# A change to a kernel

A Trainium2 kernel in raw Bass. Each change is traced through the code before it is run; then its result is given, and at the end why.

## The inputs

The reference program's inputs, by name, type and shape:

~~~text
L0_attn_x: float32 [4, 1024, 128]
L0_attn_W_in: float32 [128, 512]
L0_attn_conv_w: float32 [256, 4]
L0_attn_conv_b: float32 [256]
L0_attn_W_xproj: float32 [256, 40]
L0_attn_W_dt: float32 [8, 256]
L0_attn_b_dt: float32 [256]
L0_attn_A_log: float32 [256, 16]
L0_attn_D: float32 [256]
L0_attn_W_out: float32 [256, 128]
L0_ffn_wg: float32 [128, 8]
L0_ffn_w1: float32 [8, 128, 512]
L0_ffn_b1: float32 [8, 512]
L0_ffn_w2: float32 [8, 512, 128]
L0_ffn_b2: float32 [8, 128]
L1_attn_Wq: float32 [128, 128]
L1_attn_Wk: float32 [128, 128]
L1_attn_Wv: float32 [128, 128]
L1_attn_Wo: float32 [128, 128]
L1_attn_Wf1: float32 [128, 8]
L1_attn_Wf2: float32 [8, 128]
L1_attn_Wg1: float32 [128, 8]
L1_attn_Wg2: float32 [8, 128]
L1_attn_norm_weight: float32 [128]
L1_ffn_phi_w: float32 [2048, 128]
L1_ffn_phi_b: float32 [2048]
L1_ffn_expert_w: float32 [64, 128, 128]
L1_ffn_expert_b: float32 [64, 128]
~~~

## The kernel

This version passes the check below. Parts that the changes do not touch are left out, as marked.

~~~python
from contextlib import ExitStack
import numpy as np
import concourse.bass as bass
from concourse import mybir
F32 = mybir.dt.float32
BF16 = mybir.dt.bfloat16
U32 = mybir.dt.uint32
ALU = mybir.AluOpType
ACT = mybir.ActivationFunctionType
AX = mybir.AxisListType.X
P = 128
CHUNK = 512
EPS = 1e-5
LOWEST = -3.0e38
BATCH, TIME, D = 4, 1024, 128
TOKENS = BATCH * TIME
TILES = TOKENS // P
PER_BATCH = TIME // P
HALVES = TIME // CHUNK
CHUNKS = TOKENS // CHUNK
# ... lines 21 to 23 left out
CAP = K * (TOKENS // E)
SLOTS = E * CAP
ROW = D + 1
EC = CAP // CHUNK
FAR = float(1 << 20)
# ... lines 29 to 35 stand in the diff
ST = SOFT // P
EPT = P // PSLOT
NH = NEXP // 2
UNITS = 2 * TILES
# ... lines 40 to 42 left out
GROUP = 4
PUT = 8
ENGINES = 5
KEPT = (0, 2)
# ... lines 47 to 53 stand in the diff
NB = 4
ROUTES = ((0, 1), (1, 3), (3, 5), (5, 7), (7, 8))
R = len(ROUTES) + 1
# ... lines 57 to 66 left out
def build(nc, a, out, disp, ytok, bvals, vrows, lrows):
    with ExitStack() as ctx:
        def sb(name, shape, dt=F32):
            return ctx.enter_context(nc.sbuf_tensor(name, shape, dt))
        sems = {}
        def sem(name):
            if name not in sems:
                sems[name] = ctx.enter_context(nc.semaphore(name))
            return sems[name]
        def ds(start, size):
            return bass.ds(start, size)
# ... lines 78 to 85 left out
        loads = [[], []]
# ... lines 87 to 91 left out
        ident = resident("ident", [P, P], a["k_ident"])
# ... lines 93 to 97 left out
        W_in = resident("W_in", [P, 2 * DI], a["L0_attn_W_in"])
        conv_w = resident("conv_w", [P, DT, DCONV], a["L0_attn_conv_w"].rearrange("(k p) n -> p k n", p=P))
        conv_b = resident("conv_b", [P, DT], a["h_conv_b"])
        W_x = resident("W_x", [P, DT, RANK + 2 * DS], a["L0_attn_W_xproj"].rearrange("(k p) n -> p k n", p=P))
        W_dt = resident("W_dt", [P, DI], a["h_W_dt"])
        A_log = resident("A_log", [P, DT, DS], a["L0_attn_A_log"].rearrange("(k p) n -> p k n", p=P))
        D_skip = resident("D_skip", [P, DT], a["h_D"])
        W_out = resident("W_out", [P, DT, D], a["L0_attn_W_out"].rearrange("(k p) n -> p k n", p=P))
        phiT = sb("c_phiT", [P, SOFT])
# ... lines 107 to 111 left out
        Wo = resident("Wo", [P, D], a["L1_attn_Wo"])
        Wfg1 = resident("Wfg1", [P, P], a["h_Wfg1"])
        Wfg2 = resident("Wfg2", [P, 2, D], a["h_Wfg2"])
# ... lines 115 to 127 stand in the diff
        ln_s = sb("ln_s", [P, 9, TILES])
        stage = sb("stage", [P, HALVES, CHUNK])
        ARENA = 120 * 256
        arena = sb("arena", [P, ARENA])
        class Cut:
            def __init__(self):
                self.at = 0
            def __call__(self, shape, dt=F32):
                n = int(np.prod(shape))
# ... lines 137 to 147 left out
                    t = t.rearrange("p (a b c) -> p a b c", b=shape[1], c=shape[2])
                return t
        cut = Cut()
# ... lines 151 to 159 stand in the diff
        dtile = cut([EC, PER_CHUNK, ROW])
        dT = stage
        hT = cut([EC, HB, CHUNK])
# ... lines 163 to 178 left out
        cut = Cut()
        dts = cut([BATCH, TIME])
        sp_relu = cut([SP, DT * CHUNK])
        uc = cut([DT, BATCH, TIME])
# ... lines 183 to 196 stand in the diff
        Bs = cut([NB, TIME])
        states = cut([NW - 2, TIME])
        w = [phiT[:, TIME * j:TIME * (j + 1)] for j in range(2)] + [states[:, j, :] for j in range(NW - 2)]
        dlt = [delta, delta2]
        BCf = dts[0:2 * DS, :, :].rearrange("p b t -> p (b t)")
        cut = Cut()
# ... lines 203 to 206 left out
        vb = [cut([TIME]) for _ in range(NB - 1)]
        cut.at = NEXP * D + ST * D
# ... lines 209 to 225 left out
        cut = Cut()
# ... lines 227 to 239 left out
        cut.at = NEXP * D
        Yt = cut([ST, D])
        Lt = [cut([SOFT])]
        cut.at = eb_at
# ... lines 244 to 258 left out
        def pbank(i, n=1):
            return ps[:, i, :] if n == 1 else ps[:, i:i + n, :].rearrange("p a b -> p (a b)")
# ... lines 261 to 277 left out
        def weighed(g):
            return pbank((2, 3, 5, 6)[g % 4])
        def below(i, n):
            return isinstance(i, int) and i < n
# ... lines 282 to 303 left out
        def hold(eng, s, value):
            eng.wait_ge(s, value)
            if not isinstance(value, int):
                eng.nop(nofuse=True)
# ... lines 308 to 326 left out
        def _(sp_):
# ... lines 328 to 330 left out
            def clear_wide(t, name):
                n = 8 * t.shape[1]
                sp_.dma_start(t.rearrange("(p a c) d -> p a (c d)", p=P, c=8),
                              blank[:, 0:n].unsqueeze(1).to_broadcast([P, SLOTS // P // 8, n])).then_inc(sem(name), 16)
# ... lines 335 to 342 left out
            def clear(t, name):
                width = t.shape[1]
                sp_.dma_start(t.rearrange("(p a) d -> p a d", p=P),
                              zero[:, 0:width].unsqueeze(1).to_broadcast([P, SLOTS // P, width])).then_inc(sem(name), 16)
            for dst, src in loads[1]:
                sp_.dma_start(dst, src).then_inc(sem("consts1"), 16)
            def experts(m, k):
# ... lines 350 to 363 left out
                def rows(chunk, c, turned):
                    if not below(turned, 1):
                        sp_.wait_ge(sem("d_T"), turned)
                        sp_.wait_ge(sem("y_at"), turned)
                    sp_.dma_start(dtile[:, c, :, :], dsp[:, ds(chunk, 1), :, :].rearrange("p a j d -> p (a j) d"))\
                        .then_inc(sem(f"d_in{c}"), 16)
                def pair(i, first, last=False):
                    for p in range(2):
                        if not (last and p == 1):
                            for c in range(EC):
                                rows(4 * i + 2 * p + 2 + c, c, 16 * m + 4 * i + 2 * p + c + 1)
                            if not (first and p == 0):
# ... lines 376 to 390 left out
                    stage_end(sp_, k + 1)
            experts(0, 0)
            sp_.wait_ge(sem("gated"), CHUNKS)
# ... lines 394 to 405 stand in the diff
                if n in POOL_STATES:
                    i = nth(g, POOL_STATES)
                    if i >= 2:
                        sp_.wait_ge(sem("term_pool"), i - 1)
                    else:
                        sp_.wait_ge(sem("delta"), DT * (CHUNKS - 1 + i))
                    sp_.dma_start(Cs[:, i % 2, :], bvals[DS + n, TIME * b:TIME * (b + 1)].partition_broadcast(P)).then_inc(sem(f"Cs{i % 2}"), 16)
            sp_.wait_ge(sem("scan_sum"), SCANS)
# ... lines 414 to 418 left out
            def soft(s):
                ebs = a["L1_ffn_expert_b"].rearrange("(s j) h -> j s h", j=EPT)
                def expert_weights(i):
# ... lines 422 to 424 left out
                    elif i < ST + EPT:
                        j = i - ST
                        sp_.dma_start(eb[PSLOT * j:PSLOT * (j + 1), :, :], ebs[j].partition_broadcast(PSLOT)).then_inc(sem("we"), 16)
                def load_rows(t):
# ... lines 429 to 431 left out
                    if t >= len(Lt):
                        sp_.wait_ge(sem("turned"), TURNED_STATES + 2 * (TILES * s + t - len(Lt) + 1))
# ... lines 434 to 454 left out
            for b in range(BATCH):
# ... lines 456 to 462 left out
                for v in range(HD):
                    n = HD * b + v
                    if n >= NB:
                        sp_.wait_ge(sem("scan_in"), SCANS + n + 1 - NB)
                    sp_.dma_start(vb[n % NB], rows_by_v[v].unsqueeze(1).to_broadcast([HEADS, HD, TIME]))\
                        .then_inc(sem(f"row_in{n % NB}"), 16)
# ... lines 469 to 484 left out
        def _(pool):
# ... lines 486 to 492 left out
            def experts(m, k):
# ... lines 494 to 505 left out
                def store(i, first, last=False):
                    for r in range(YR):
                        hold(pool, sem("y_out"), done(m, YR * i + r))
                        for j in range(PER_CHUNK):
                            if last and r >= 2 and j:
                                pool.wait_ge(sem("y_out"), done(m, YR * i + r, j))
                            pool.indirect_dma_start(
                                ytok[m], bass.IndirectOffsetOnAxis(ap=y_at[:, PER_CHUNK * r + j:PER_CHUNK * r + j + 1], axis=0),
                                yo[:, r, j, :], None, bounds_check=K * TOKENS - 1, oob_is_err=False)\
# ... lines 515 to 523 left out
            pool.memset(dts[:, :, :], 0.0).then_inc(sem("ones"), 1)
            def step_size(v):
                b, h = v // 2, v % 2
                pool.wait_ge(sem("sp3"), v + 1)
                for d in range(DT):
                    part = slice(CHUNK * d, CHUNK * (d + 1))
                    pool.tensor_tensor(dlt[d][:, b * TIME + CHUNK * h:b * TIME + CHUNK * (h + 1)], sp_relu[:, v % SP, part],
                                       sp_ln[:, v % SP, part], ALU.add).then_inc(sem("delta"), 1)
            def input_term(g):
                b, d, n = unit(g)
                hold(pool, sem("dtu"), g // DS + 1)
                hold(pool, sem(f"row_in{g % NB}"), 16 * (g // NB + 2))
                if g >= NW:
# ... lines 537 to 543 stand in the diff
                i = nth(g, POOL_STATES)
                hold(pool, sem(f"Cs{i % 2}"), 16 * (i // 2 + 1))
                pool.tensor_tensor(w[g % NW], w[g % NW], Cs[:, i % 2, :], ALU.mult).then_inc(sem("term_pool"), 1)
            for v in range(CHUNKS - 1):
# ... lines 548 to 551 left out
            pool.wait_ge(sem("delta"), DT * CHUNKS)
            for g in range(0, SCANS, 2):
                if g + 2 < SCANS:
                    input_term(g + 2)
                if g and (g - 1) % DS in POOL_STATES:
                    output_term(g - 1)
                if g + 2 < SCANS:
                    input_term(g + 3)
            output_term(SCANS - 1)
            pool.drain().then_inc(sem("stage"), 1)
            experts(1, 2)
            def soft(s, k, beside=None):
# ... lines 564 to 590 left out
                for c in range(CHUNKS):
                    if c:
                        pool.wait_ge(sem("mS_ps"), CHUNKS * s + c)
                    pool.tensor_copy(mxW, mxC[0][:, PER_CHUNK * c:PER_CHUNK * (c + 1), :].unsqueeze(2)
                                     .to_broadcast([P, PER_CHUNK, EPT, PSLOT])).then_inc(sem("mxW"), 1)
            soft(0, 3)
            def product(n):
                b, v = n // HD, n % HD
                pool.wait_ge(sem(f"row_in{n % NB}"), 16 * (SCANS // NB + 2 + (TILES + n) // NB))
# ... lines 600 to 603 left out
                if n >= NKV:
                    pool.wait_ge(sem("scan_sum"), SCANS + n + 1 - NKV)
                pool.tensor_tensor(kv[n % NKV], k_s[:, b % 2, :], vb[n % NB], ALU.mult).then_inc(sem("scan_in"), 1)
            def query_term(n):
                if n % HD == 0:
                    pool.wait_ge(sem("kq"), 4 * (n // HD + 1))
                pool.wait_ge(sem("scan"), SCANS + n + 1)
# ... lines 611 to 634 left out
        def _(act):
            chain = Chain(act, "act_chain")
# ... lines 637 to 653 left out
            def ln_copies(n, b, h, bank):
                c = 2 * b + h
                if n in KEPT:
                    hold(act, sem("ln_x"), 8 * n + c + 1)
                    act.activation(XN[:, ds(4 * c, 4), 0:D], stage[:, h, :].rearrange("p (j d) -> p j d", d=D),
                                   ACT.Copy).then_inc(sem("ln_keep"), 1)
                hold(act, sem("ln_T"), 8 * n + c + 1)
                rows = P - 1 if n == 3 else P
                act.activation(XT[0:rows, ds(b, 1), CONV_PAD + CHUNK * h:CONV_PAD + CHUNK * (h + 1)].rearrange("p a t -> p (a t)"),
                               pbank(bank)[0:rows, :], ACT.Copy).then_inc(sem("ln_XT"), 1)
# ... lines 664 to 676 left out
            def first_taps(v, h):
                for d in range(DT):
# ... lines 679 to 681 left out
                    act.activation(cacc[:, d, :], tap(d, h, 0), ACT.Copy, scale=conv_w[:, d, 0:1]).then_inc(sem(f"tap{d}"), 1)
            def experts(m, k):
# ... lines 684 to 690 left out
                if m == 0:
                    act.wait_ge(sem("consts1"), 16 * len(loads[1]))
# ... lines 693 to 699 left out
                def evac_T(v, c):
                    hold(act, sem("d_T"), v + 1)
                    act.activation(dT[:, c, :], pbank(c), ACT.Copy).then_inc(sem("dT"), 1)
# ... lines 703 to 736 left out
            def project(b, first):
                for h in range(HALVES):
                    v = 2 * b + h
                    if not (first and h == 0):
                        copy_u(v, b, h, first)
                        first_taps(v, h)
                    for d in range(DT):
                        hold(act, sem("z_ps"), DT * v + d + 1)
                        act.activation(zs[:, d, ds(b, 1), CHUNK * h:CHUNK * (h + 1)].rearrange("p a t -> p (a t)"),
                                       pbank(2 + d), ACT.Silu).then_inc(sem("zs"), 1)
                    if not (first and h == 0):
                        low_rank(v - 1, b if h else b - 1, 1 - h)
                    for d in range(DT):
                        hold(act, sem(f"conv{d}"), v + 1)
                        act.activation(uc[:, d, ds(b, 1), CHUNK * h:CHUNK * (h + 1)].rearrange("p a t -> p (a t)"), cacc[:, d, :],
# ... lines 752 to 758 stand in the diff
                               pbank(6 + h)[0:LOW, :], ACT.Copy).then_inc(sem("dts"), 1)
            repeat(act, BATCH, project)
            low_rank(CHUNKS - 1, BATCH - 1, 1)
# ... lines 762 to 767 left out
            def decay(g):
# ... lines 769 to 771 left out
                if g % (DT * DS) == 0:
                    act.wait_ge(sem("delta"), DT * 2 * (b + 1))
                act.activation(pbank(4 - 2 * (g % 2), 2), dlt[d][:, TIME * b:TIME * (b + 1)], ACT.Exp, scale=A_neg[:, d, n:n + 1])\
# ... lines 775 to 781 stand in the diff
                    act.wait_ge(sem("yz"), q)
# ... lines 783 to 808 stand in the diff
                    decay(g + 2)
                weigh_turned(g)
                if g % DS == 0 and g:
                    skip(g // DS)
                if g >= DS and g % DS == 4 and g // DS + 1 < GROUPS:
                    step_sizes(g // DS + 1)
                if g + 3 < SCANS:
# ... lines 816 to 823 left out
            def soft(s, k, beside=None, ahead=None):
                base = UNITS * s
                def copy_xt(t, r):
                    if not below(t, 2):
                        hold(act, sem("L"), base + 2 * t - 2)
                    act.activation(xts[:, r, :], XT[:, ds(t // PER_BATCH, 1), ds(CONV_PAD + (P * t) % TIME, P)]
                                   .rearrange("p a t -> p (a t)"), ACT.Copy).then_inc(sem("xts"), 1)
                def copy_xn(t, r):
                    if not below(t, 2):
                        hold(act, sem("slotX"), base + 2 * t - 2)
                    act.activation(xns[:, r, :], XN[:, ds(t, 1), 0:D].rearrange("p a d -> p (a d)"),
                                   ACT.Copy).then_inc(sem("xns"), 1)
                def copy_L(u, r):
# ... lines 837 to 841 left out
                    act.activation(Lc[:, r, :], pbank(2 * (r % 2), 2), ACT.Copy).then_inc(sem("Lc"), 1)
# ... lines 843 to 873 left out
                first = TILES * s
                def slots_root(h):
                    act.wait_ge(sem("slot_v"), 2 * s + h + 1)
                    chain(act.activation(slotB[:, 1024 * h:1024 * (h + 1)], pbank(4 + 2 * h, 2), ACT.Ln, bias=eps[:, :]))
                    act.activation(slotB[:, 1024 * h:1024 * (h + 1)], slotB[:, 1024 * h:1024 * (h + 1)], ACT.Exp,
                                   scale=-0.5).then_inc(sem("slot_r"), 1)
# ... lines 880 to 886 left out
                def exp_T(t, p):
                    v = first + t
                    act.wait_ge(sem("turned"), TURNED_STATES + 2 * v + p + 1)
# ... lines 890 to 895 left out
                def inverse_sum(t):
# ... lines 897 to 900 left out
                    if t >= len(Rz):
                        act.wait_ge(sem("weighed"), TURNED_STATES + v + 1 - len(Rz))
                    act.activation(Rz[t % len(Rz)], lnz, ACT.Exp, scale=-1.0).then_inc(sem("Rz"), 1)
                def copy_maxima(c):
                    act.wait_ge(sem("mS_ps"), CHUNKS * s + c + 1)
                    if c:
                        act.wait_ge(sem("fill"), 2 * (first + PER_CHUNK * c))
                    act.activation(mS, maxima_bank(c), ACT.Copy, scale=-1.0).then_inc(sem("mS"), 1)
# ... lines 909 to 959 left out
                act.activation(Wo[:, :], Wo[:, :], ACT.Copy, scale=norm_w[:, 0:1]).then_inc(sem("Wo_w"), 1)
# ... lines 961 to 971 left out
            def value_rows(x):
                if x >= 2:
                    act.preload_act_table(ACT.Sigmoid)
                for h in range(HALVES):
# ... lines 976 to 978 left out
                    act.activation(v_s[:, x % 2, CHUNK * h:CHUNK * (h + 1)], gla_bank(x, "v", h), ACT.Copy).then_inc(sem("v_s"), 1)
            def low_rows(x):
                for h in range(HALVES):
                    act.wait_ge(sem("low_ps"), 2 * x + h + 1)
                    act.activation(low[:, h, :], gla_bank(x, "low", h), ACT.Copy).then_inc(sem("low"), 1)
# ... lines 984 to 1004 left out
            def forget_bank(b):
                act.wait_ge(sem("fg"), 4 * b + 2)
                if b:
                    act.wait_ge(sem("scan"), SCANS + HD * b)
                else:
                    act.wait_ge(sem("kq"), 2)
                act.activation(pbank(0, 2), f_s, ACT.Copy).then_inc(sem("f_bank"), 1)
            def query_bank(b):
                act.wait_ge(sem("kq"), 4 * (b + 1))
                if b:
                    act.wait_ge(sem("term_dve"), DVE_TERMS + len(BY_DVE) * b)
                act.activation(pbank(2, 2), q_s[:, b % 2, :], ACT.Copy).then_inc(sem("q_bank"), 1)
# ... lines 1017 to 1022 left out
            def root(y):
# ... lines 1024 to 1029 left out
                for h in range(HALVES):
                    act.wait_ge(sem("rms0"), 2 * y + h + 1)
                    act.activation(rms[:, h, :], rms[:, h, :], ACT.Exp, scale=-0.5).then_inc(sem("rms"), 1)
# ... lines 1033 to 1100 left out
            act.wait_ge(sem("scan_in"), SCANS + HD * BATCH)
            soft(1, 5, last_batch, third_batch)
        @block.vector
        def _(dve):
            chain = Chain(dve, "dve_chain")
# ... lines 1106 to 1121 left out
            def ln_apply(n, c, h, tiles=PER_CHUNK):
                v = 8 * n + c
                dve.wait_ge(sem("ln_rstd"), v + 1)
                if not (isinstance(v, int) and v < 2):
                    dve.wait_ge(sem("ln_T"), v - 1)
                    if n in KEPT and not (isinstance(c, int) and c < 2):
                        dve.wait_ge(sem("ln_keep"), 8 * KEPT.index(n) + c - 1)
# ... lines 1129 to 1179 left out
            def number_rows():
                chain(dve.tensor_copy(XN[:, :, D], row_id[:, :]))
# ... lines 1182 to 1187 left out
            for c in range(CHUNKS):
# ... lines 1189 to 1191 left out
                if c == 1:
                    dve.wait_ge(sem("consts0"), 16 * len(loads[0]))
                    chain(dve.tensor_scalar(tri[:, :], tri_f, -1.0, None, ALU.add))
# ... lines 1195 to 1200 left out
                if c in CHOOSE:
                    choose(0, CHOOSE[c])
            ln_apply(0, CHUNKS - 1, 1)
# ... lines 1204 to 1216 stand in the diff
                ok = g64[1].rearrange("p (a b) -> p a b", b=TILES)
                dve.tensor_tensor(d21, g1[1], g1[0], ALU.subtract).then_inc(sem("gates"), 1)
                chain(dve.tensor_scalar(ok, place, CAP + 0.5, None, ALU.is_lt))
                dve.wait_ge(sem("g_exp"), m + 1)
                chain(dve.tensor_scalar(den, e2, 1.0, None, ALU.add))
                chain(dve.reciprocal(gt1, den))
                chain(dve.tensor_tensor(gt2, e2, gt1, ALU.mult))
                for q, g in enumerate((gt1, gt2)):
                    chain(dve.scalar_tensor_tensor(gate[:, q, :], g, 0.5, ok[:, q, :], ALU.mult, ALU.mult))
# ... lines 1226 to 1233 left out
                def places(v, r, loaded, used):
                    rows = dtile[:, r % 2, :, D]
                    dve.wait_ge(sem(f"d_in{r % 2}"), 16 * loaded)
                    if not below(used, 1):
# ... lines 1238 to 1242 left out
                def add_bias(n, r, e):
                    dve.wait_ge(sem("l2"), done(m, n))
                    dve.tensor_tensor(yo[:, r, :, :], pbank(6 + r % 2).rearrange("p (j d) -> p j d", d=D),
                                      b2[:, ds(e, 1), :].to_broadcast([P, PER_CHUNK, D]), ALU.add).then_inc(sem("y_out"), 1)
# ... lines 1247 to 1272 left out
                if m == 0:
                    chain(dve.memset(u_pad[:, :, 0:CONV_PAD], 0.0))
                    dve.nop().then_inc(sem("prepared"), 1)
                for grp in range(TILES // GROUP):
                    dve.wait_ge(sem("y_sum"), 8 * m + grp + 1)
                    xb = X[:, GROUP * grp:GROUP * (grp + 1), :]
                    dve.tensor_tensor(xb, xb, weighed(grp).rearrange("p (j d) -> p j d", d=D), ALU.add)\
# ... lines 1280 to 1284 left out
                        ln_apply(2 * m + 1, grp - 1, (grp - 1) % 2, DVE_SCALES)
                ln_shift(2 * m + 1, CHUNKS - 1)
                ln_apply(2 * m + 1, CHUNKS - 1, 1, DVE_SCALES)
# ... lines 1288 to 1304 stand in the diff
                    for j in range(1, DCONV):
                        for d in range(DT):
# ... lines 1307 to 1314 stand in the diff
                dve.wait_ge(sem("x_ps"), v + 1)
                if v >= SP:
                    dve.wait_ge(sem("delta"), DT * (v + 1 - SP))
                dve.tensor_scalar(sp_relu[:, v % SP, :], x, 0.0, None, ALU.max).then_inc(sem("relu"), 1)
# ... lines 1319 to 1325 stand in the diff
            dve.wait_ge(sem("delta"), DT * (CHUNKS - 2))
            def steps_times_u(q):
                b, d = q // DT, q % DT
                dve.tensor_tensor(dtu[:, q % 2, :], dlt[d][:, TIME * b:TIME * (b + 1)], uc[:, d, b, :], ALU.mult)\
                    .then_inc(sem("dtu"), 1)
            def spread_steps_times_u(q):
                b, d = q // DT, q % DT
                dve.wait_ge(sem("scan_in"), DS * (q - 1))
                dve.wait_ge(sem("scan_fill"), 2 * q - 1)
                dve.tensor_tensor(dtu[:, q % 2, :], pbank(0, 2), uc[:, d, b, :], ALU.mult).then_inc(sem("dtu"), 1)
            def scan(g):
                dve.wait_ge(sem("dA"), g + 1)
                dve.wait_ge(sem("scan_in"), g + 1)
                dve.tensor_tensor_scan(w[g % NW], pbank(4 - 2 * (g % 2), 2), w[g % NW], 0.0, ALU.mult, ALU.add)\
                    .then_inc(sem("scan"), 1)
            def output_term(g):
                dve.wait_ge(sem("scan"), g + 1)
                dve.wait_ge(sem("bc"), nth(g, DVE_STATES) + 2)
                dve.tensor_tensor(w[g % NW], w[g % NW], pbank(0, 2), ALU.mult).then_inc(sem("term_dve"), 1)
            def gated(q):
                b, d = q // DT, q % DT
                dve.wait_ge(sem("scan_sum"), DS * (q + 1))
# ... lines 1348 to 1361 left out
            dve.wait_ge(sem("scan_sum"), SCANS - 1)
# ... lines 1363 to 1384 left out
            def soft(s, k, beside=None):
# ... lines 1386 to 1424 left out
                first = TILES * s
# ... lines 1426 to 1437 left out
                def weigh(t):
                    dve.wait_ge(sem("Rz"), first + t + 1)
                    dve.tensor_tensor(Ec[t % RING], Ec[t % RING], Rz[t % len(Rz)].unsqueeze(1).to_broadcast([P, ST, P]), ALU.mult)\
                        .then_inc(sem("weighed"), 1)
                def residual(t0, t1):
                    dve.wait_ge(sem("Y"), first + t1)
# ... lines 1444 to 1456 left out
                def fill_second(p):
                    dve.wait_ge(sem("mS"), CHUNKS * s + 1)
                    dve.wait_ge(sem("Ec"), 2 * first + p + 1)
                    dve.tensor_copy(pbank(2 * p, 2).rearrange("p (a b) -> p a b", b=P),
                                    mS[:, P:2 * P].unsqueeze(1).to_broadcast([P, ST // 2, P])).then_inc(sem("fill"), 1)
# ... lines 1462 to 1468 left out
                for g in SLOT_BANKS:
                    dve.wait_ge(sem("Yt_ps"), 4 * s + SLOT_BANKS.index(g) + 1)
# ... lines 1471 to 1506 left out
            def scan(n):
# ... lines 1508 to 1510 left out
                dve.wait_ge(sem("scan_in"), SCANS + n + 1)
                dve.tensor_tensor_scan(kv[n % NKV], pbank(0, 2), kv[n % NKV], 0.0, ALU.mult, ALU.add)\
                    .then_inc(sem("scan"), 1)
            def query_term(n):
                dve.wait_ge(sem("scan"), SCANS + n + 1)
                dve.wait_ge(sem("q_bank"), n // HD + 1)
                dve.tensor_tensor(kv[n % NKV], kv[n % NKV], pbank(2, 2), ALU.mult).then_inc(sem("term_dve"), 1)
            def gated(y):
                dve.wait_ge(sem("scan_sum"), SCANS + HD * (y + 1))
# ... lines 1520 to 1579 left out
        def _(pe):
            pe.wait_ge(sem("ones"), 7)
            pe.wait_ge(sem("consts0"), 16 * len(loads[0]))
# ... lines 1583 to 1634 left out
            def project_u(v, b, h):
                for d in range(DT):
                    if not below(v, 1):
                        pe.wait_ge(sem("u_sb"), DT * (v - 1) + d + 1)
                    pe.matmul(pbank(d), W_in[:, P * d:P * (d + 1)], xt(b, h), start=True, stop=True).then_inc(sem("u_ps"), 1)
# ... lines 1640 to 1720 left out
            def project(b, first):
                for h in range(HALVES):
                    v = 2 * b + h
                    if first and h == 0:
                        pe.wait_ge(sem("gated"), CHUNKS)
                    else:
                        if first:
                            pe.wait_ge(sem("ln_XT"), 2 * CHUNKS)
                        project_u(v, b, h)
                    for d in range(DT):
                        if not (first and h == 0):
                            pe.wait_ge(sem("zs"), DT * (v - 1) + d + 1)
                        pe.matmul(pbank(2 + d), W_in[:, DI + P * d:DI + P * (d + 1)], xt(b, h), start=True, stop=True)\
                            .then_inc(sem("z_ps"), 1)
                    if not (first and h == 0):
                        low_rank(v - 1, b if h else b - 1, 1 - h)
# ... lines 1737 to 1752 stand in the diff
                    ins = pe.matmul(pbank(DT * h + d), W_dt[:, P * d:P * (d + 1)], dts[:, b, CHUNK * h:CHUNK * (h + 1)],
                                    start=True, stop=True)
                ins.then_inc(sem("x_ps"), 1)
            pe.wait_ge(sem("u_sb"), DT * CHUNKS)
            steps(0)
            low_rank(CHUNKS - 1, BATCH - 1, 1)
# ... lines 1759 to 1798 stand in the diff
                pe.wait_ge(sem("term_pool" if by_pool else "term_dve"), nth(g, POOL_STATES if by_pool else DVE_STATES) + 1)
                for h in range(HALVES):
                    ins = pe.matmul(pbank(6 + h), ident[:, :], w[g % NW][:, CHUNK * h:CHUNK * (h + 1)],
                                    start=False, stop=(g % DS == DS - 1), skip_group_check=True)
                ins.then_inc(sem("scan_sum"), 1)
            def project_out(c):
# ... lines 1805 to 1808 left out
                for j in range(PER_CHUNK):
                    t = PER_CHUNK * c + j
                    at = P * (t % PER_BATCH)
                    for d in range(DT):
                        ins = pe.matmul(projected(c)[:, P * j:P * (j + 1)], uc[:, d, t // PER_BATCH, at:at + P], W_out[:, d, :],
                                        start=(d == 0), stop=(d == DT - 1))
                ins.then_inc(sem("m_out"), 1)
            for g in range(0, SCANS, 2):
# ... lines 1817 to 1819 left out
                if (g + 1) % DS in DVE_STATES:
                    spread(g + 1)
                if g == SCANS - 2:
                    pe.wait_ge(sem("scan"), SCANS - 1)
# ... lines 1824 to 1832 left out
            pe.wait_ge(sem("yz"), GROUPS)
# ... lines 1834 to 1836 left out
            pe.wait_ge(sem("consts1"), 16 * (len(loads[1]) + 1))
# ... lines 1838 to 1841 left out
            def soft(s, k, beside=None):
                base = UNITS * s
                pe.wait_ge(sem("consts1"), 16 * (len(loads[1]) + 2))
# ... lines 1845 to 1891 left out
                first = TILES * s
                def turn_maxima(c):
# ... lines 1894 to 1896 left out
                    else:
                        pe.wait_ge(sem("lnz"), first + PER_CHUNK * c - 2)
# ... lines 1899 to 1903 left out
                def turn_logits(t):
                    v = first + t
                    pe.wait_ge(sem(f"row_in{t % len(Lt)}"), loaded_rows(s, t))
                    for p in range(2):
# ... lines 1908 to 1913 left out
                        ins.then_inc(sem("turned"), 1)
                def total(t):
# ... lines 1916 to 1921 left out
                    if t == 1:
                        pe.wait_ge(sem("Yt"), 4 * s + SLOT_BANKS.index(0) + 1)
                    pe.matmul(pbank(4)[:, 0:P], same_p[:, :], part[t % 2], start=True, stop=True).then_inc(sem("total"), 1)
                def combine(t):
# ... lines 1926 to 1932 left out
                    pe.wait_ge(sem("weighed"), TURNED_STATES + v + 1)
# ... lines 1934 to 1937 left out
                def slot_outputs():
                    pe.wait_ge(sem("slot_r"), 2 * (s + 1))
                    pe.wait_ge(sem("we"), 16 * (ST + EPT) * (s + 1))
                    for g in SLOT_BANKS:
                        pe.wait_ge(sem("slot_t"), 2 * s + g // 2 + 1)
                        if g == 0:
                            pe.wait_ge(sem("lnz"), first + 1)
                        for t in range(4):
                            for j in range(EPT):
                                n = EPT * (4 * g + t) + j
                                ins = pe.matmul(pbank(4 + g)[PSLOT * j:PSLOT * (j + 1), P * t:P * (t + 1)],
                                                slotA[:, PSLOT * n:PSLOT * (n + 1)], We[:, n, :], start=True, stop=True,
                                                skip_group_check=True)
# ... lines 1951 to 2055 left out
            def sum_heads(n):
                b, v = n // HD, n % HD
                if v in BY_DVE:
                    pe.wait_ge(sem("term_dve"), DVE_TERMS + len(BY_DVE) * b + BY_DVE.index(v) + 1)
                else:
                    pe.wait_ge(sem("term_pool"), POOL_TERMS + len(BY_POOL) * b + BY_POOL.index(v) + 1)
# ... lines 2062 to 2066 left out
                ins.then_inc(sem("scan_sum"), 1)
# ... lines 2068 to 2123 left out
def constants():
    i = np.arange(P)
    f = np.float32
    hs = np.zeros((P, HD, P), f)
    for v in range(HD):
        for h in range(HEADS):
            hs[h * HD:(h + 1) * HD, v, h * HD + v] = 1.0
    return {
        "k_ident": np.eye(P, dtype=f),
# ... lines 2133 to 2139 stand in the diff
        "k_head_mean": (i[:, None] // HD == i[None, :] // HD).astype(f) / HD,
        "k_head_sum": hs,
    }
def kernel(**inputs):
    import concourse.bacc as bacc
    from concourse.bass_utils import run_bass_kernel_spmd
    arr = {k: np.ascontiguousarray(v) for k, v in inputs.items()}
    col = lambda v: np.ascontiguousarray(v.reshape(-1, P).T)
    arrays = {k: arr[k] for k in (
        "L0_attn_x", "L0_attn_W_in", "L0_attn_conv_w", "L0_attn_W_xproj", "L0_attn_A_log", "L0_attn_W_out", "L0_ffn_wg",
        "L0_ffn_w1", "L0_ffn_w2", "L0_ffn_b2", "L1_attn_Wq", "L1_attn_Wk", "L1_attn_Wv", "L1_attn_Wo", "L1_ffn_phi_b", "L1_ffn_expert_w", "L1_ffn_expert_b")}
    arrays["h_b1"] = np.ascontiguousarray(arr["L0_ffn_b1"].reshape(E, HB, P).transpose(2, 0, 1))
    arrays["h_Wfg1"] = np.zeros((P, P), arr["L1_attn_Wf1"].dtype)
    arrays["h_Wfg1"][:, :HD], arrays["h_Wfg1"][:, HD:2 * HD] = arr["L1_attn_Wf1"], arr["L1_attn_Wg1"]
    arrays["h_Wfg2"] = np.zeros((P, 2, D), arr["L1_attn_Wf2"].dtype)
# ... lines 2155 to 2161 stand in the diff
    arrays.update(constants())
    nc = bacc.Bacc("TRN2", target_bir_lowering=False, num_devices=1)
    a, named = {}, {}
    for name, v in arrays.items():
# ... lines 2166 to 2169 left out
    ytok = [nc.dram_tensor(f"token_outputs{m}", (K * TOKENS, D), F32, kind="Internal").ap() for m in range(2)]
    bvals = nc.dram_tensor("state_gates", (2 * DS, TOKENS), F32, kind="Internal").ap()
    vrows = nc.dram_tensor("value_rows", (BATCH, D, TIME), F32, kind="Internal").ap()
    lrows = nc.dram_tensor("logit_rows", (TOKENS, SOFT), F32, kind="Internal").ap()
    build(nc, a, out, disp, ytok, bvals, vrows, lrows)
    r = run_bass_kernel_spmd(nc, [named], core_ids=[0])
    return r.results[0]["out_x"]
~~~

## The check

Each version is built for the chip and then run in the instruction-level simulator with its race detector on. The run must end, and the outputs must be finite and agree with the reference within bounds. A version can fail by a data race, a semaphore race, a deadlock, NaN or inf, wrong values, a read of memory that it has not written, or a refusal by the build. The simulator fills memory that was never written with NaN and refuses most reads of bytes that still belong to an earlier tile.

## Change 1, to the kernel above

~~~diff
--- before.py
+++ after.py
@@ -29,7 +29,7 @@
 DI, DS, DCONV, RANK = 256, 16, 4, 8
 DT = DI // P
 CONV_PAD = DCONV - 1
-LOW = 96 + RANK + 1
+LOW = 2 * DS + RANK + 1
 HEADS, HD = 16, 8
 NEXP, PSLOT = 64, 32
 SOFT = NEXP * PSLOT
@@ -47,7 +47,7 @@
 GROUPS = BATCH * DT
 SCANS = GROUPS * DS
 POOL_STATES, DVE_STATES = (1, 5, 7, 11, 15), (3, 9, 13)
-TURNED_STATES, POOL_TERMS, DVE_TERMS = SCANS // 2, GROUPS * len(POOL_STATES), GROUPS * len(DVE_STATES)
+TURNED_STATES, POOL_TERMS, DVE_TERMS = HALVES * SCANS // 2, GROUPS * len(POOL_STATES), GROUPS * len(DVE_STATES)
 NW = 6
 YR = 4
 SP = 4
@@ -115,13 +115,12 @@
         norm_w = resident("norm_w", [P, 1], a["h_norm_w"])
         head_mean = resident("head_mean", [P, P], a["k_head_mean"])
         tri = sb("tri", [P, P], BF16)
-        row32 = sb("row32", [96, 32], BF16)
         onesb = sb("onesb", [P, P], BF16)
         mean_w = sb("mean_w", [P, P])
         segs = sb("segs", [P, 44 * E])
         eps = sb("eps", [P, 1])
         zero = sb("zero", [P, ROW])
-        W_bc3 = sb("W_bc3", [P, DT, LOW])
+        W_low = sb("W_low", [P, DT, LOW])
         one_row = sb("one_row", [P, LOW], BF16)
         A_neg = sb("A_neg", [P, DT, DS])
         stats = sb("stats", [P, TILES, 6])
@@ -151,9 +150,7 @@
         cut.at = ARENA - 6 * P
         setup_at = cut.at
         tri_f = cut([P])
-        row32_f = cut([32])[0:96, :]
         loads[0].append((tri_f, a["k_tri"]))
-        loads[1].append((row32_f, a["k_row32"]))
         cut = Cut()
         w1s = cut([2, H])
         w2s = cut([2, HB, D])
@@ -183,14 +180,12 @@
         zs = cut([DT, BATCH, TIME])
         delta = XN[:, :, :].rearrange("p a b -> p (a b)")[:, 0:BATCH * TIME]
         delta2 = cut([BATCH * TIME])
-        BCs = cut([TOKENS], BF16)
+        C_rows = cut([2, TIME])[0:len(DVE_STATES), :, :]
         sp_ln = XT[:, :, CONV_PAD:]
         CT = W_in[:, :].rearrange("p (a n) -> p a n", n=DS)
         turned = stage[:, :, :].rearrange("p h (j c) -> p (h j) c", c=P)
         u_pad = delta[:, 0:DT * (CONV_PAD + TIME)].rearrange("p (d t) -> p d t", d=DT)
         cacc = delta[:, 2560:2560 + DT * CHUNK].rearrange("p (d t) -> p d t", d=DT)
-        bcf = delta[:, 3584:3584 + CHUNK]
-        bcm = delta[:, 2304:2560].bitcast(BF16)
         cut.at = 0
         dtu = XT[:, 0:2, CONV_PAD:]
         Cs = XT[:, 2:4, 1:1 + TIME]
@@ -394,12 +389,21 @@
             clear(disp[1], "disp_zero")
             clear(ytok[1], "ytok_zero")
             for v in range(CHUNKS):
-                sp_.wait_ge(sem("dts"), 2 * (v + 1))
+                sp_.wait_ge(sem("dts"), v + 1)
                 sp_.dma_start(bvals[:, CHUNK * v:CHUNK * (v + 1)], BCf[:, CHUNK * v:CHUNK * (v + 1)]).then_inc(sem("stored"), 16)
             sp_.wait_ge(sem("stored"), 16 * CHUNKS)
+            def gate_rows(b):
+                for i, n in enumerate(DVE_STATES):
+                    sp_.dma_start(C_rows[i:i + 1, b % 2, :], bvals[DS + n:DS + n + 1, TIME * b:TIME * (b + 1)]).then_inc(sem("C_rows"), 16)
             sp_.wait_ge(sem("x_ps"), CHUNKS)
+            sp_.wait_ge(sem("bc"), 1)
             for g in range(SCANS):
                 b, d, n = unit(g)
+                if g in (NB, 2 * NB):
+                    gate_rows(g // NB - 1)
+                if d == 0 and n == 8 and 1 <= b < BATCH - 1:
+                    sp_.wait_ge(sem("bc"), 1 + DT * len(DVE_STATES) * b)
+                    gate_rows(b + 1)
                 if g >= NB:
                     sp_.wait_ge(sem("scan_in"), g + 1 - NB)
                 sp_.dma_start(Bs[:, g % NB, :], bvals[n, TIME * b:TIME * (b + 1)].partition_broadcast(P)).then_inc(sem(f"row_in{g % NB}"), 16)
@@ -537,7 +541,7 @@
                     if g % 2:
                         hold(pool, sem("scan_sum"), g + 1 - NW)
                     else:
-                        hold(pool, sem("turned"), (g - NW) // 2 + 1)
+                        hold(pool, sem("turned"), HALVES * ((g - NW) // 2 + 1))
                 pool.tensor_tensor(w[g % NW], dtu[:, g // DS % 2, :], Bs[:, g % NB, :], ALU.mult).then_inc(sem("scan_in"), 1)
             def output_term(g):
                 hold(pool, sem("scan"), g + 1)
@@ -752,7 +756,6 @@
                                        ACT.Silu, bias=conv_b[:, d:d + 1]).then_inc(sem("uc"), 1)
             def low_rank(v, b, h):
                 hold(act, sem("bc_ps"), v + 1)
-                act.activation(BCs[0:96, ds(b * TIME + CHUNK * h, CHUNK)], pbank(6 + h)[0:96, :], ACT.Copy).then_inc(sem("dts"), 1)
                 if below(v, 1):
                     act.wait_ge(sem("ones"), 8)
                 act.activation(dts[0:LOW, ds(b, 1), CHUNK * h:CHUNK * (h + 1)].rearrange("p a t -> p (a t)"),
@@ -775,7 +778,9 @@
                     .then_inc(sem("dA"), 1)
             def output_gates():
                 act.wait_ge(sem("bc"), 1)
-                act.activation(W_in[:, :], pbank(0), ACT.Copy).then_inc(sem("BCs"), 1)
+                for h in range(2):
+                    act.activation(W_in[:, 256 * h:256 * (h + 1)].rearrange("p (a n) -> p a n", n=DS),
+                                   pbank(4 + h).rearrange("p (a n) -> p a n", n=2 * DS)[:, :, DS:], ACT.Copy).then_inc(sem("C_cols"), 1)
             def skip(q):
                 b, d = q // DT, q % DT
                 if q:
@@ -783,26 +788,25 @@
                 act.activation(pbank(6, 2), uc[:, d, b, :], ACT.Copy, scale=D_skip[:, d:d + 1]).then_inc(sem("scan_fill"), 1)
             def step_sizes(q):
                 b, d = q // DT, q % DT
-                act.wait_ge(sem("weighed"), (DS * (q - 1) + 6) // 2)
+                act.wait_ge(sem("weighed"), HALVES * (DS * (q - 1) + 6) // 2)
                 act.activation(pbank(0, 2), dlt[d][:, TIME * b:TIME * (b + 1)], ACT.Copy).then_inc(sem("scan_fill"), 1)
             def weigh_turned(g):
                 b, d, n = unit(g)
-                if g:
-                    act.wait_ge(sem("scan_sum"), g - 1)
-                act.wait_ge(sem("turned"), g // 2 + 1)
-                if g == 0:
-                    act.wait_ge(sem("BCs"), CHUNKS + 1)
-                for j in range(PER_BATCH):
-                    ins = act.activation(turned[:, j, :], pbank(j // 4)[:, P * (j % 4):P * (j % 4 + 1)], ACT.Copy,
-                                         scale=CT[:, PER_BATCH * b + j, n:n + 1])
-                ins.then_inc(sem("weighed"), 1)
+                for h in range(HALVES):
+                    act.wait_ge(sem("turned"), HALVES * (g // 2) + h + 1)
+                    for j in range(4):
+                        ins = act.activation(turned[:, 4 * h + j, :], pbank(h)[:, P * j:P * (j + 1)], ACT.Copy,
+                                             scale=CT[:, PER_BATCH * b + 4 * h + j, n:n + 1])
+                    ins.then_inc(sem("weighed"), 1)
             for v in range(CHUNKS - 1):
                 softplus(v)
+                if v == 1:
+                    output_gates()
+            act.wait_ge(sem("C_cols"), 2)
             decay(0)
             softplus(CHUNKS - 1)
             decay(1)
-            output_gates()
-            act.wait_ge(sem("BCs"), CHUNKS)
+            act.wait_ge(sem("dts"), CHUNKS)
             skip(0)
             for g in range(0, SCANS, 2):
                 if g + 2 < SCANS:
@@ -1204,13 +1208,11 @@
             route_rest(0)
             def derive():
                 dve.wait_ge(sem("consts1"), 16 * len(loads[1]))
-                dve.tensor_copy(W_bc3[:, :, 96:96 + RANK], W_x[:, :, 0:RANK])
-                dve.memset(W_bc3[:, :, 96 + RANK:97 + RANK], 0.0)
+                dve.tensor_copy(W_low[:, :, 0:2 * DS], W_x[:, :, RANK:RANK + 2 * DS])
+                dve.tensor_copy(W_low[:, :, 2 * DS:2 * DS + RANK], W_x[:, :, 0:RANK])
+                dve.memset(W_low[:, :, 2 * DS + RANK:LOW], 0.0)
                 chain(dve.memset(one_row[:, :], 0.0))
-                dve.memset(one_row[:, 96 + RANK:97 + RANK], 1.0 / P)
-                for j in range(3):
-                    dve.tensor_copy(W_bc3[:, :, 32 * j:32 * (j + 1)], W_x[:, :, RANK:RANK + 32])
-                chain(dve.tensor_copy(row32[:, :], row32_f))
+                chain(dve.memset(one_row[:, 2 * DS + RANK:LOW], 1.0 / P))
             dve.wait_ge(sem("ones"), 4)
             def experts(m, k):
                 d21, e2, den, gt1, gt2 = g1[4], g1[5], g1[6], g1[7], g1[8]
@@ -1288,17 +1290,6 @@
                 if m == 1:
                     stage_end(dve, k + 1)
             experts(0, 0)
-            def split_bc(v, b, h):
-                S = BCs[:, ds(b * TIME + CHUNK * h, CHUNK)]
-                dve.wait_ge(sem("dts"), 2 * (v + 1))
-                if not below(v, 1):
-                    dve.wait_ge(sem("BCs"), v)
-                dve.tensor_tensor(bcf[0:96, :], pbank(6 + h)[0:96, :], S[0:96, :], ALU.subtract).then_inc(sem("bc_rest"), 1)
-                dve.wait_ge(sem("bc_rest"), v + 1)
-                dve.tensor_copy(bcm[64:96, :], bcf[64:96, :]).then_inc(sem("bc_mid"), 1)
-                dve.tensor_copy(S[32:64, :], bcf[32:64, :])
-                dve.wait_ge(sem("bc_mid"), v + 1)
-                dve.tensor_tensor(S[64:96, :], bcf[64:96, :], bcm[64:96, :], ALU.subtract).then_inc(sem("BCs"), 1)
             def project(b, first):
                 for h in range(HALVES):
                     v = 2 * b + h
@@ -1307,8 +1298,6 @@
                             dve.wait_ge(sem(f"tap{d}"), 3 * v + j)
                             dve.scalar_tensor_tensor(cacc[:, d, :], tap(d, h, j), conv_w[:, d, j:j + 1], cacc[:, d, :],
                                                      ALU.mult, ALU.add).then_inc(sem(f"conv{d}" if j == DCONV - 1 else f"tap{d}"), 1)
-                    if not (first and h == 0):
-                        split_bc(v - 1, b if h else b - 1, 1 - h)
             repeat(dve, BATCH, project)
             def magnitude(v):
                 x = pbank(DT * (v % 2), DT)
@@ -1319,7 +1308,6 @@
                 dve.wait_ge(sem("relu"), v + 1)
                 dve.scalar_tensor_tensor(sp_ln[:, v % SP, :], sp_relu[:, v % SP, :], -2.0, x, ALU.mult, ALU.add).then_inc(sem("sp1"), 1)
             magnitude(0)
-            split_bc(CHUNKS - 1, BATCH - 1, 1)
             for v in range(1, CHUNKS):
                 magnitude(v)
             dve.wait_ge(sem("uc"), DT * CHUNKS)
@@ -1737,16 +1725,16 @@
             def low_rank(v, b, h):
                 pe.wait_ge(sem("uc"), DT * (v + 1))
                 if not below(v, 2):
-                    pe.wait_ge(sem("bc_rest"), v - 1)
+                    pe.wait_ge(sem("dts"), v - 1)
                 for d in range(DT):
-                    pe.matmul(pbank(6 + h)[0:LOW, :], W_bc3[:, d, :],
+                    pe.matmul(pbank(6 + h)[0:LOW, :], W_low[:, d, :],
                               uc[:, d, ds(b, 1), CHUNK * h:CHUNK * (h + 1)].rearrange("p a t -> p (a t)"), start=(d == 0), stop=False)
                 ins = pe.matmul(pbank(6 + h)[0:LOW, :], one_row[:, :], onesb[:, 0:1].to_broadcast([P, CHUNK]), start=False, stop=True)
                 ins.then_inc(sem("bc_ps"), 1)
             repeat(pe, BATCH, project)
             def steps(v):
                 b, h = v // 2, v % 2
-                pe.wait_ge(sem("dts"), 2 * (v + 1))
+                pe.wait_ge(sem("dts"), v + 1)
                 if v >= 2:
                     pe.wait_ge(sem("sp1"), v - 1)
                 for d in range(DT):
@@ -1759,40 +1747,45 @@
             pe.wait_ge(sem("zs"), DT * CHUNKS)
             for v in range(1, CHUNKS):
                 steps(v)
+                if v == 1:
+                    pe.wait_ge(sem("dts"), CHUNKS)
+                    for j in range(TILES):
+                        at = 2 * DS * (j % 16)
+                        ins = pe.transpose(pbank(4 + j // 16)[:, at:at + 2 * DS], BCf[:, P * j:P * (j + 1)], ident[0:2 * DS, 0:2 * DS])
+                    ins.then_inc(sem("bc"), 1)
             pe.wait_ge(sem("sp1"), CHUNKS - 1)
-            pe.wait_ge(sem("BCs"), CHUNKS)
-            for j in range(TILES):
-                ins = pe.matmul(pbank(0)[:, DS * j:DS * (j + 1)], BCs[0:96, P * j:P * (j + 1)], row32[:, DS:2 * DS], start=True, stop=True)
-            ins.then_inc(sem("bc"), 1)
             def bank_free(g):
-                if g == 0:
-                    pe.wait_ge(sem("BCs"), CHUNKS + 1)
-                elif (g - 1) % DS in DVE_STATES:
+                if g and (g - 1) % DS in DVE_STATES:
                     pe.wait_ge(sem("term_dve"), nth(g - 1, DVE_STATES) + 1)
                 if g >= DS and g % DS == 6 and g // DS + 1 < GROUPS:
                     pe.wait_ge(sem("dtu"), g // DS + 2)
             def turn_state(g):
                 pe.wait_ge(sem("scan"), g + 1)
                 if g:
-                    pe.wait_ge(sem("weighed"), g // 2)
+                    pe.wait_ge(sem("weighed"), HALVES * (g // 2))
                 bank_free(g)
-                for j in range(PER_BATCH):
-                    ins = pe.transpose(pbank(j // 4)[:, P * (j % 4):P * (j % 4 + 1)], w[g % NW][:, P * j:P * (j + 1)], ident[:, :])
-                ins.then_inc(sem("turned"), 1)
+                for h in range(HALVES):
+                    for j in range(4):
+                        ins = pe.transpose(pbank(h)[:, P * j:P * (j + 1)], w[g % NW][:, CHUNK * h + P * j:CHUNK * h + P * (j + 1)],
+                                           ident[:, :])
+                    ins.then_inc(sem("turned"), 1)
             def add_turned(g):
                 if g % DS == 0:
                     pe.wait_ge(sem("scan_fill"), max(g // DS + 1, 2 * (g // DS)))
-                pe.wait_ge(sem("weighed"), g // 2 + 1)
-                for j in range(PER_BATCH):
-                    ins = pe.matmul(pbank(6 + j // 4)[:, P * (j % 4):P * (j % 4 + 1)], turned[:, j, :], ident[:, :],
-                                    start=False, stop=False, is_transpose=True, skip_group_check=True)
+                for h in range(HALVES):
+                    pe.wait_ge(sem("weighed"), HALVES * (g // 2) + h + 1)
+                    for j in range(4):
+                        ins = pe.matmul(pbank(6 + h)[:, P * j:P * (j + 1)], turned[:, 4 * h + j, :], ident[:, :],
+                                        start=False, stop=False, is_transpose=True, skip_group_check=True)
                 ins.then_inc(sem("scan_sum"), 1)
             def spread(g):
                 b, d, n = unit(g)
-                pe.wait_ge(sem("weighed"), g // 2 + 1)
-                for h in range(HALVES):
-                    ins = pe.matmul(pbank(h), row32[:, DS + n:DS + n + 1].to_broadcast([96, P]),
-                                    BCs[0:96, TIME * b + CHUNK * h:TIME * b + CHUNK * (h + 1)], start=True, stop=True)
+                pe.wait_ge(sem("C_rows"), 16 * len(DVE_STATES) * (b + 1))
+                i = DVE_STATES.index(n)
+                for h in range(HALVES):
+                    pe.wait_ge(sem("weighed"), HALVES * (g // 2) + h + 1)
+                    ins = pe.matmul(pbank(h), ident[0:len(DVE_STATES), i:i + 1].to_broadcast([len(DVE_STATES), P]),
+                                    C_rows[:, b % 2, CHUNK * h:CHUNK * (h + 1)], start=True, stop=True)
                 ins.then_inc(sem("bc"), 1)
             def add(g):
                 by_pool = g % DS in POOL_STATES
@@ -2133,7 +2126,6 @@
         "k_tri": (i[:, None] <= i[None, :]).astype(f),
         "k_row_id": (K * np.arange(TOKENS).reshape(P, TILES) + 1).astype(f),
         "k_rev": np.broadcast_to(np.arange(E, 0, -1).astype(f), (P, E)).copy(),
-        "k_row32": (np.arange(96)[:, None] % 32 == np.arange(32)[None, :]).astype(f),
         "k_center": (np.eye(P) - (i[:, None] == P - 1)).astype(f),
         "k_ones": np.ones((1, BATCH, TIME), f),
         "k_same_p": (i[:, None] % PSLOT == i[None, :] % PSLOT).astype(f),
@@ -2155,7 +2147,7 @@
     arrays["h_Wfg2"][:HD, 0], arrays["h_Wfg2"][HD:2 * HD, 1] = arr["L1_attn_Wf2"], arr["L1_attn_Wg2"]
     arrays["h_conv_b"] = col(arr["L0_attn_conv_b"])
     arrays["h_W_dt"] = np.zeros((P, DI), arr["L0_attn_W_dt"].dtype)
-    arrays["h_W_dt"][96:96 + RANK], arrays["h_W_dt"][96 + RANK] = arr["L0_attn_W_dt"], arr["L0_attn_b_dt"]
+    arrays["h_W_dt"][2 * DS:2 * DS + RANK], arrays["h_W_dt"][2 * DS + RANK] = arr["L0_attn_W_dt"], arr["L0_attn_b_dt"]
     arrays["h_D"] = col(arr["L0_attn_D"])
     arrays["h_phi_wT"] = np.ascontiguousarray(arr["L1_ffn_phi_w"].T)
     arrays["h_norm_w"] = col(arr["L1_attn_norm_weight"])
~~~

### Trace

1. Hunks in order.
 - `LOW` goes from 105 to 2*16+8+1 = 41.
 - `TURNED_STATES` becomes 2*128//2 = 128 (was 64).
 - `row32` is removed, and `W_bc3` becomes `W_low` [P,2,41].
 - `row32_f` and its entry in `loads[1]` go.
 - `BCs` (4096 BF16) becomes `C_rows` (2x1024 F32, partitions 0-2). `bcf` and `bcm` go.
 - Sync: the `dts` wait is halved, `gate_rows` is new on semaphore `C_rows`, and a `bc` >= 1 wait is new.
 - Pool: the `turned` wait is doubled.
 - Scalar: one `dts` increment per chunk; `output_gates` reads banks 4, 5 into `W_in` and increments `C_cols`; `weigh_turned` works in halves and loses its `scan_sum` wait.
 - Vector: `derive` is rewritten and `split_bc` removed.
 - Tensor: `low_rank` waits on `dts`; there are 32 transposes into banks 4, 5; `turn_state` increments per half, and `add_turned` and `spread` wait per half.
 - Host: `k_row32` goes and the `h_W_dt` rows move.

2. Layout of the low rows. `W_low` columns 0:32 are `W_x[:, :, RANK:RANK+32]`, columns 32:40 the rank part, column 40 zero. `one_row` column 40 is 1/128, summed over 128 partitions, giving 1. `h_W_dt` rows 32:40 hold W_dt and row 40 the bias. These match. `dts` rows 41 to 127 must be written and finite for the full-height matmul in `steps`. `pool.memset(dts[:, :, :], 0.0)` supplies them, and the scalar engine waits `ones` >= 8 before writing rows 0:41. Closed.

3. Space. `BCs` took 4096*2 = 8192 bytes per partition and `C_rows` takes 2048*4 = 8192. The arena layout does not move. The `W_low` copies are unchained, but two chained memsets follow them on the in-order Vector queue, before `prepared`. The body of `Chain` is left out; the old code likewise relied on a trailing chained instruction there.

4. `dts` counts. The scalar engine now increments once per chunk, 8 in all. Sync waits v+1 before storing chunk v, and tensor `steps(v)` waits v+1. Tensor `low_rank(v)` reuses bank 6+h, last read for chunk v-2, and waits `dts` >= v-1, which is that read's count. `skip(0)` writes banks 6, 7 after `dts` >= 8. The reader `split_bc` is gone, so nothing else needs to be awaited there. Closed.

5. The transposes. After `steps(1)` the tensor engine waits `dts` >= 8. Could that hang? The last scalar `low_rank(CHUNKS - 1, ...)` runs before any softplus and needs only `bc_ps`, issued by the tensor engine before this point. No cycle. Each input is [32,128] F32, the identity is [32,32], and the output is [128,32]. Tile j lands in bank 4+j//16 at 32*(j%16), so j=31 ends at column 512 of bank 5. `output_gates` takes columns 16:32 of each 32, 16 tiles per half, into 256 columns of `W_in`. That fits `CT` with n=16. It reads after `bc` >= 1, behind every projection matmul in tensor order.

6. Bank reuse. `decay(0)` writes banks 4, 5 after the `C_cols` >= 2 wait. Earlier scalar reads of transposed LN banks are covered by `ln_XT` >= 2*CHUNKS on the tensor engine. `turn_state(0)` writes banks 0, 1; their last x was chunk 6, and `sp1` >= 7 covers it. Sync overwrites `BCf` through `Bs` only after `stored`, `x_ps` >= 8 and `bc` >= 1. Closed.

7. Half counts. For g=0 `turned` reaches 1 and 2; for g=2, 3 and 4; for g=126, 127 and 128. `turn_state(2)` waits `weighed` >= 2. Pool `input_term(6)` waits `turned` >= 2, which is state 0 complete. `step_sizes(q)` for q=2 waits 2*(16+6)//2 = 22; state 20 leaves `weighed` at 2*(10+1) = 22. The final 128 equals the new `TURNED_STATES`. Closed.

8. Removed `scan_sum` wait. Could `turned` be overwritten while `add_turned(g-2)` reads it? If `add_turned(g-2)` precedes `turn_state(g)` on the tensor queue, its completion precedes the `turned` count, since the Trainium skill's TensorE page says matmuls complete in program order. The loop lines giving that order are left out, so this carries no finding.

9. `spread`. The weights are `ident[0:3, i:i+1]` broadcast to [3,128], against `C_rows` [3,512], both F32. The result is row i on all partitions, and all three rows are loaded. `DVE_STATES.index(n)` matches the loading order. Slot reuse: `gate_rows(2)` overwrites slot 0 after `bc` >= 1+2*3*1 = 7, when all six spreads of batch 0 are done. `gate_rows(3)` waits 13. The data overwrite is ordered.

10. Semaphore `C_rows`. Each `gate_rows` issues three DMAs with `.then_inc(sem("C_rows"), 16)`, 48 in all. Batches 0 and 1 use different slots but one semaphore. The first consumer is `spread(3)`, with `pe.wait_ge(sem("C_rows"), 16 * len(DVE_STATES) * (b + 1))`, which is >= 48. Can batch 1's DMAs be in flight before batch 0's have landed?

11. Sync by hand. At g=4, `gate_rows(0)` is issued. The waits before g=8 are `scan_in` >= 1, 2, 3, 4 at g=4..7, `delta` >= 16 at n=5, and `term_pool` >= 1 at n=7 (i=2). Then `gate_rows(1)` is issued at g=8. `scan_in` 4 comes from `input_term(3)`, which needs `dtu` and the row of g=3. `term_pool` 1 is `output_term(1)`, which needs scan 2, `Cs1` or `Cs0`, and in Pool order `input_term(4)`, hence the row of g=4. None of these waits on `C_rows`, and none waits for `spread(3)`.

12. Does the landed row of g=4, issued after `gate_rows(0)`, prove those three landed? The Trainium skill's DMA page says completion is not FIFO per issuing engine, and that two DMAs in flight sharing one semaphore can let a wait pass before the earlier one has landed. So the increments of six DMAs may be unordered on one semaphore. A value of 48 can be two rows of batch 0 and one of batch 1. The neighbouring streams split exactly this case: `row_in{g % NB}` and `Cs{i % 2}` give each slot its own semaphore. The doubt stays open.

13. A middle trip. `gate_rows(2)` at g=40 waits `bc` >= 7, met by batch 0's spreads, while the wait for 96 starts at `spread(35)`. Before g=40 Sync has `scan_in` >= 36 and `term_pool` >= 11 (state 33, scan 34). Neither requires `spread(35)`, so the increments of batch 1's and batch 2's rows may also be unordered on the same semaphore.

14. Weighing. Layout, counts, banks and slot overwrites close on the printed lines; the order behind the dropped `scan_sum` wait is unseen. The fault met first is the `C_rows` wait for 48, which increments of `gate_rows(1)` can help meet in place of those of `gate_rows(0)`. The forecast is that the race detector reports a semaphore race on `C_rows`.

Verdict before the run: it fails with a semaphore race (chance of passing: 14 in 100).

### Result

The version failed with a semaphore race.

~~~text
SemaphoreRace: SP (I-240) increments semaphore 139:C_rows from 48 to 64 and is not ordered after PE (I-12122)'s wait for it >= 48, which can be met by SP (I-225) (incremented it to 16), SP (I-226) (incremented it to 32), SP (I-227) (incremented it to 48) and also by SP (I-226) (incremented it to 32), SP (I-227) (incremented it to 48) and this update: on hardware the wait may pass after either.
~~~

## Trying a fix

Steps 10 to 12 found it: PE's wait for 48 in `spread` belongs to batch 0, the updates to 16, 32 and 48 are `gate_rows(0)`, and 48 to 64 is the first of `gate_rows(1)`. One semaphore per slot of `C_rows` also cures step 13.

~~~diff
--- before.py
+++ after.py
@@ -395,5 +395,5 @@
             def gate_rows(b):
                 for i, n in enumerate(DVE_STATES):
-                    sp_.dma_start(C_rows[i:i + 1, b % 2, :], bvals[DS + n:DS + n + 1, TIME * b:TIME * (b + 1)]).then_inc(sem("C_rows"), 16)
+                    sp_.dma_start(C_rows[i:i + 1, b % 2, :], bvals[DS + n:DS + n + 1, TIME * b:TIME * (b + 1)]).then_inc(sem(f"C_rows{b % 2}"), 16)
             sp_.wait_ge(sem("x_ps"), CHUNKS)
             sp_.wait_ge(sem("bc"), 1)
@@ -1781,5 +1781,5 @@
             def spread(g):
                 b, d, n = unit(g)
-                pe.wait_ge(sem("C_rows"), 16 * len(DVE_STATES) * (b + 1))
+                pe.wait_ge(sem(f"C_rows{b % 2}"), 16 * len(DVE_STATES) * (b // 2 + 1))
                 i = DVE_STATES.index(n)
                 for h in range(HALVES):
~~~

Batches 0 and 1 no longer share a count. Each slot is awaited at 48, then 96, and its second trio starts only after `bc` reaches 7 or 13, behind every spread that waited for 48. The cost is one more semaphore. The main remaining risk is a hidden fault: the order of `add_turned` and `turn_state` behind the dropped `scan_sum` wait rests on left-out lines. A pass is more likely than not. Chance of passing: 80 in 100.

The patched version passed the check.

The run confirms that one semaphore per slot closes the reported race, and the check found no second fault; the patched version was not run on a chip. The patch cures, and no wait was added to Sync. The trace's doubt about the order behind the dropped `scan_sum` wait was a guess at left-out lines, and the check passed with that wait still gone. The row streams printed beside `gate_rows` need no mending.

## Why change 1 failed

The rule is the one on the Trainium skill's DMA page: completions are not FIFO per issuing engine, so a count that different sets of the DMAs in flight can reach does not name the transfers that landed. Before the change, `BCs` was written by the scalar and vector engines and no DMA took part.

That page reports stale data when two DMAs in flight share a semaphore (not run on a chip here).

The trace in hindsight. The forecast of a semaphore race on `C_rows` was right. Steps 10 to 12 decided it, and their finding on the semaphore's count holds. Step 12's "two rows of batch 0 and one of batch 1" is the message's second set, and the result settles that doubt. Step 11 left "`Cs1` or `Cs0`" open; the first pool state has i=0, so it is `Cs0`. Step 13's counts for batches 1 and 2 recount correctly (36, 11, 96), but the message does not report those batches; the patch parts those two as well. Steps 3, 6 and 8 leaned on left-out lines: the body of `Chain`, the LN banks, and the loop order behind the dropped `scan_sum` wait.

To carry over. When a change adds DMAs into alternating slots, check every wait that counts them. An increment that the wait does not count must be ordered after the wait, or after the increments that the wait does count. Each slot can have its own semaphore, with its next group held back until the slot's wait has passed. With one shared semaphore, the issuer can wait for the earlier group's full count, or for its consumer, before it issues the next group. The three DMAs of one group may share a semaphore, because the wait asks for all 48 and no other increment can stand in for one of them.
